# Placement of the den and turn_sums stages within a step of the cross-engine schedule, with the vector load table re-wrapped

A Trainium2 kernel in raw Bass, reviewed for correctness before it was run.

## The reference

~~~python
import numpy as np
import jax
import jax.numpy as jnp
def _softmax(x, axis=-1):
    return jax.nn.softmax(x, axis=axis)
def _gelu(x):
    return jax.nn.gelu(x, approximate=True)
def _silu(x):
    return jax.nn.silu(x)
def _sigmoid(x):
    return jax.nn.sigmoid(x)
def _layernorm(x, axis=-1, eps=1e-05):
    m = jnp.mean(x, axis=axis, keepdims=True)
    v = jnp.var(x, axis=axis, keepdims=True)
    return (x - m) / jnp.sqrt(v + eps)
def _scatter_add(tgt, idx, src, axis=0):
    return tgt.at[idx].add(src)
def _segment_sum(src, seg, n):
    return jax.ops.segment_sum(src, seg, n)
kernel_name = 'mk_conv_attn_hybrid_d2_conv_nchw512_r4_e61d72'
def setup_inputs(seed: int=0):
    np.random.seed(seed)
    _w = jnp.asarray
    def _rec_inputs():
        import jax
        import jax.numpy as jnp
        _gk = jax.random.key(seed)
        x = -0.0003929 + 0.9999 * jax.random.normal(jax.random.fold_in(_gk, 1), (32, 128, 32, 32), jnp.float32)
        return x
    x = _rec_inputs()
    def _L0_conv_setup():
        import jax, jax.numpy as jnp
        import numpy as np
        GROUPS = 8
        N_HEADS = 1
        EPS = 1e-05
        def group_norm(x, gamma, beta):
            B, C, H, W = x.shape
            xg = x.reshape(B, GROUPS, C // GROUPS, H, W)
            mu = xg.mean(axis=(2, 3, 4), keepdims=True)
            var = xg.var(axis=(2, 3, 4), keepdims=True)
            xn = ((xg - mu) * jax.lax.rsqrt(var + EPS)).reshape(B, C, H, W)
            return xn * gamma[None, :, None, None] + beta[None, :, None, None]
        key = jax.random.key(seed)
        ks = jax.random.split(key, 7)
        C = 128
        B, H, W = (32, 32, 32)
        s_in = 1.0 / np.sqrt(C)
        return {'x': jax.random.normal(ks[0], (B, C, H, W), dtype=jnp.float32), 'norm_w': jnp.ones((C,), dtype=jnp.float32), 'norm_b': jnp.zeros((C,), dtype=jnp.float32), 'qkv_w': jax.random.uniform(ks[1], (3 * C, C), jnp.float32, -s_in, s_in), 'qkv_b': jax.random.uniform(ks[2], (3 * C,), jnp.float32, -s_in, s_in), 'proj_w': jax.random.uniform(ks[3], (C, C), jnp.float32, -s_in, s_in), 'proj_b': jax.random.uniform(ks[4], (C,), jnp.float32, -s_in, s_in)}
    _L0_conv_all = _L0_conv_setup()
    _L0_conv_in = {k: v for k, v in _L0_conv_all.items() if k in ('norm_w', 'norm_b', 'qkv_w', 'qkv_b', 'proj_w', 'proj_b')}
    del _L0_conv_all
    def _L1_attn_setup():
        import jax, jax.numpy as jnp
        import numpy as np
        S, R, DH = (8, 2, 16)
        key = jax.random.key(seed)
        ks = jax.random.split(key, 7)
        b, n, dim = (2, 512, 128)
        def w(k, i, o):
            return jax.random.normal(k, (i, o), dtype=jnp.float32) / np.sqrt(i)
        return {'x': jax.random.normal(ks[0], (b, n, dim), dtype=jnp.float32), 'wq_s': w(ks[1], dim, S * DH), 'wk_s': w(ks[2], dim, S * DH), 'wv_r': w(ks[3], dim, R * DH), 'wq_r': w(ks[4], dim, S * DH), 'wk_ret': w(ks[5], DH, DH), 'w_out': w(ks[6], S * DH, dim)}
    _L1_attn_all = _L1_attn_setup()
    _L1_attn_in = {k: v for k, v in _L1_attn_all.items() if k in ('wq_s', 'wk_s', 'wv_r', 'wq_r', 'wk_ret', 'w_out')}
    del _L1_attn_all
    def _L1_ffn_setup():
        import jax, jax.numpy as jnp
        import numpy as np
        BLOCK = 16
        NF4_TABLE = jnp.array([-1.0, -0.6961928009986877, -0.5250730514526367, -0.39491748809814453, -0.28444138169288635, -0.18477343022823334, -0.09105003625154495, 0.0, 0.07958029955625534, 0.16093020141124725, 0.24611230194568634, 0.33791524171829224, 0.44070982933044434, 0.5626170039176941, 0.7229568362236023, 1.0], dtype=jnp.float32)
        def _dequant_nf4(qidx, scales):
            w = NF4_TABLE[qidx].reshape(-1, BLOCK) * scales[:, None]
            return w.reshape(qidx.shape)
        key = jax.random.key(seed)
        k1, k2, k3, k4 = jax.random.split(key, 4)
        x = jax.random.normal(k1, (4, 2048, 128), dtype=jnp.float32)
        qidx = jax.random.randint(k2, (128, 128), 0, 16, dtype=jnp.int32)
        scales = jax.random.uniform(k3, (1024,), dtype=jnp.float32)
        W = jax.random.normal(k4, (128, 128), dtype=jnp.float32) * (1.0 / np.sqrt(512.0))
        return {'x': x, 'qidx': qidx, 'scales': scales, 'W': W}
    _L1_ffn_all = _L1_ffn_setup()
    _L1_ffn_in = {k: v for k, v in _L1_ffn_all.items() if k in ('qidx', 'scales', 'W')}
    del _L1_ffn_all
    return {'x': x, 'L0_conv_norm_w': _L0_conv_in['norm_w'], 'L0_conv_norm_b': _L0_conv_in['norm_b'], 'L0_conv_qkv_w': _L0_conv_in['qkv_w'], 'L0_conv_qkv_b': _L0_conv_in['qkv_b'], 'L0_conv_proj_w': _L0_conv_in['proj_w'], 'L0_conv_proj_b': _L0_conv_in['proj_b'], 'L1_attn_wq_s': _L1_attn_in['wq_s'], 'L1_attn_wk_s': _L1_attn_in['wk_s'], 'L1_attn_wv_r': _L1_attn_in['wv_r'], 'L1_attn_wq_r': _L1_attn_in['wq_r'], 'L1_attn_wk_ret': _L1_attn_in['wk_ret'], 'L1_attn_w_out': _L1_attn_in['w_out'], 'L1_ffn_qidx': _L1_ffn_in['qidx'], 'L1_ffn_scales': _L1_ffn_in['scales'], 'L1_ffn_W': _L1_ffn_in['W']}
def reference(x, L0_conv_norm_w, L0_conv_norm_b, L0_conv_qkv_w, L0_conv_qkv_b, L0_conv_proj_w, L0_conv_proj_b, L1_attn_wq_s, L1_attn_wk_s, L1_attn_wv_r, L1_attn_wq_r, L1_attn_wk_ret, L1_attn_w_out, L1_ffn_qidx, L1_ffn_scales, L1_ffn_W):
    import jax
    import jax.numpy as jnp
    def _L0_conv_ref(x, norm_w, norm_b, qkv_w, qkv_b, proj_w, proj_b):
        import jax, jax.numpy as jnp
        import numpy as np
        GROUPS = 8
        N_HEADS = 1
        EPS = 1e-05
        def group_norm(x, gamma, beta):
            B, C, H, W = x.shape
            xg = x.reshape(B, GROUPS, C // GROUPS, H, W)
            mu = xg.mean(axis=(2, 3, 4), keepdims=True)
            var = xg.var(axis=(2, 3, 4), keepdims=True)
            xn = ((xg - mu) * jax.lax.rsqrt(var + EPS)).reshape(B, C, H, W)
            return xn * gamma[None, :, None, None] + beta[None, :, None, None]
        B, C, H, W = x.shape
        h = group_norm(x, norm_w, norm_b)
        qkv = jnp.einsum('bchw,oc->bohw', h, qkv_w) + qkv_b[None, :, None, None]
        q, k, v = jnp.split(qkv, 3, axis=1)
        to_tok = lambda t: t.reshape(B, C, H * W).transpose(0, 2, 1)
        q, k, v = (to_tok(q), to_tok(k), to_tok(v))
        scale = (C // N_HEADS) ** (-0.5)
        attn = jax.nn.softmax(jnp.einsum('bnc,bmc->bnm', q, k) * scale, axis=-1)
        out = jnp.einsum('bnm,bmc->bnc', attn, v)
        out = out.transpose(0, 2, 1).reshape(B, C, H, W)
        out = jnp.einsum('bchw,oc->bohw', out, proj_w) + proj_b[None, :, None, None]
        return x + out
    def _L1_attn_ref(x, wq_s, wk_s, wv_r, wq_r, wk_ret, w_out):
        import jax, jax.numpy as jnp
        import numpy as np
        S, R, DH = (8, 2, 16)
        b, n, dim = x.shape
        scale = DH ** (-0.5)
        sq = (x @ wq_s).reshape(b, n, S, DH).transpose(0, 2, 1, 3) * scale
        sk = (x @ wk_s).reshape(b, n, S, DH).transpose(0, 2, 1, 3)
        rv = (x @ wv_r).reshape(b, n, R, DH).transpose(0, 2, 1, 3)
        search_sim = jnp.einsum('bsid,bsjd->bsij', sq, sk)
        search_attn = jax.nn.softmax(search_sim, axis=-1)
        retrieved = jnp.einsum('bsij,brjd->bsird', search_attn, rv)
        rq = (x @ wq_r).reshape(b, n, S, DH).transpose(0, 2, 1, 3) * scale
        rk = retrieved @ wk_ret
        retrieval_sim = jnp.einsum('bsid,bsird->bsir', rq, rk)
        retrieval_attn = jax.nn.softmax(retrieval_sim, axis=-1)
        out = jnp.einsum('bsir,bsird->bsid', retrieval_attn, retrieved)
        out = out.transpose(0, 2, 1, 3).reshape(b, n, S * DH)
        return out @ w_out
    def _L1_ffn_ref(x, qidx, scales, W):
        import jax, jax.numpy as jnp
        import numpy as np
        BLOCK = 16
        NF4_TABLE = jnp.array([-1.0, -0.6961928009986877, -0.5250730514526367, -0.39491748809814453, -0.28444138169288635, -0.18477343022823334, -0.09105003625154495, 0.0, 0.07958029955625534, 0.16093020141124725, 0.24611230194568634, 0.33791524171829224, 0.44070982933044434, 0.5626170039176941, 0.7229568362236023, 1.0], dtype=jnp.float32)
        def _dequant_nf4(qidx, scales):
            w = NF4_TABLE[qidx].reshape(-1, BLOCK) * scales[:, None]
            return w.reshape(qidx.shape)
        w_lora = _dequant_nf4(qidx, scales)
        y = jnp.einsum('bsd,od->bso', x, w_lora)
        out = jnp.einsum('bsd,od->bso', y, W)
        return out
    def _gn(v, G=32, eps=1e-05):
        B_, C_, H_, W_ = v.shape
        g = v.reshape(B_, G, C_ // G, H_, W_)
        m = jnp.mean(g, axis=(2, 3, 4), keepdims=True)
        s = jnp.var(g, axis=(2, 3, 4), keepdims=True)
        return ((g - m) / jnp.sqrt(s + eps)).reshape(v.shape)
    def _ln_c(v, eps=1e-06):
        m = jnp.mean(v, axis=1, keepdims=True)
        s = jnp.var(v, axis=1, keepdims=True)
        return (v - m) / jnp.sqrt(s + eps)
    def _ln_t(v, eps=1e-05):
        m = jnp.mean(v, axis=-1, keepdims=True)
        s = jnp.var(v, axis=-1, keepdims=True)
        return (v - m) / jnp.sqrt(s + eps)
    def _to_tokens(v):
        B_, C_, H_, W_ = v.shape
        return v.reshape(B_, C_, H_ * W_).transpose(0, 2, 1)
    def _from_tokens(t, like):
        B_, C_, H_, W_ = like.shape
        return t.transpose(0, 2, 1).reshape(B_, C_, H_, W_)
    x = _L0_conv_ref(x, L0_conv_norm_w, L0_conv_norm_b, L0_conv_qkv_w, L0_conv_qkv_b, L0_conv_proj_w, L0_conv_proj_b)
    t = _to_tokens(x)
    t = t + _L1_attn_ref(_ln_t(t), L1_attn_wq_s, L1_attn_wk_s, L1_attn_wv_r, L1_attn_wq_r, L1_attn_wk_ret, L1_attn_w_out)
    t = t + _L1_ffn_ref(_ln_t(t), L1_ffn_qidx, L1_ffn_scales, L1_ffn_W)
    x = _from_tokens(t, x)
    return x
_drawn_inputs = setup_inputs
def setup_inputs(seed=0):
    import zlib
    import numpy as np
    out = dict(_drawn_inputs(seed))
    spreads = {'L0_conv_norm_w': (1.0, 0.6), 'L0_conv_norm_b': (0.0, 0.1)}
    factors = {'L1_attn_wq_r': 7.628, 'L1_attn_wk_ret': 7.477}
    for name, (base, spread) in spreads.items():
        noise = np.random.default_rng([zlib.crc32(name.encode()), seed]).standard_normal(out[name].shape)
        drawn = base * np.exp(spread * noise) if base else spread * noise
        out[name] = jnp.asarray(drawn.astype(out[name].dtype))
    for name, factor in factors.items():
        out[name] = (out[name] * factor).astype(out[name].dtype)
    return out
~~~

## The kernel before

This version passed the check below.

Parts that the change does not touch are left out, as marked.

~~~python
from contextlib import ExitStack
import numpy as np
import concourse.bass as bass
from concourse import mybir
F32 = mybir.dt.float32
F32R = mybir.dt.float32r
I32 = mybir.dt.int32
ALU = mybir.AluOpType
ACT = mybir.ActivationFunctionType
AXIS = mybir.AxisListType
P = 128
HALF = 512
HEADS = 8
HEAD_DIM = 16
RETRIEVERS = 2
PAIRS = HEADS // 2
GROUP = 4
QUAD = 32
GROUPS_L0 = 8
EPS = 1e-5
EXP_ARG_MAX = 80.0
NF4 = [-1.0, -0.6961928009986877, -0.5250730514526367, -0.39491748809814453, -0.28444138169288635,
       -0.18477343022823334, -0.09105003625154495, 0.0, 0.07958029955625534, 0.16093020141124725,
       0.24611230194568634, 0.33791524171829224, 0.44070982933044434, 0.5626170039176941,
       0.7229568362236023, 1.0]
NF4_BLOCK = 16
VECTOR_LINKS = 61
BANKS = 7
VECTOR_LOAD = {"turn_sums": 0.3, "gate_arg": 3, "retrieve": 3, "out1": 3.5, "ffn": 2, "ln2_stats": 1.5, "ln1_stats": 1.5,
               "ln1_apply": 0.3, "ln2_apply": 0.3, "q0": 2.2, "k0": 2.2, "q1": 2, "k1": 2, "x_tokens": 2,
               "value0": 1.2, "max0": 2, "hold_tokens": 1, "take_tokens": 1, "norm_stats": 2, "norm_means": 1, "norm_moments": 1,
               "norm_group_mean": 1, "norm_apply": 1.7}
LAST_STEP_LOAD = 5
TENSOR_LOAD = {"den": 1.8, "turn_sums": 0.9, "rqk": 1.7, "mixed_channels": 0.9, "out1": 1.7, "ln2_channels": 0.9,
               "ffn": 1.7, "result": 0.9, "score0": 0.9, "value0": 1.75, "ln1_channels": 0.9, "q1": 1.7, "k1": 1.7,
               "rv": 1.7, "q0": 1.7, "k0": 1.7, "v0": 1.7, "max0": 0.45, "x_tokens": 0.9, "max_rows0": 0.9,
               "max_rows1": 0.45, "values": 0.95}
VALUES_AT = 0.3
SCORES_AT = 0.08
SCORES_SPREAD = 0.14
AHEAD = {"TAIL": -1, "HEAD": 0, "FRONT": 1, "NEXT": 2}
def banks_of(stage):
    return {
        "norm_group_mean": 1, "norm_group_var": 1, "q0": 2, "k0": 2, "v0": 2, "max0": 2, "max_rows0": 2,
        "score0": 1, "x_tokens": 2, "value0": 1, "ln1_channels": 2, "q1": 2, "k1": 2, "rv": 1,
        "scores": 1, "max1": 1, "max_rows1": 1, "rqk": 2, "den": 1, "turn_sums": 2, "mixed_channels": 2, "out1": 2,
        "ln2_channels": 2, "ffn": 2, "result": 2,
    }.get(stage, 0)
def schedule():
    steps = [[] for _ in range(32)]
    def put(step, image, stage, arg=0):
        steps[step].append((image, stage, arg))
    for phase in range(4):
        start = 8 * ((phase + 1) % 4)
        image = "HEAD" if phase < 3 else "TAIL"
        put(start + 1, image, "evict_u", phase)
        put(start + 1, image, "den", phase)
        turn = start + (2 if phase == 3 else 3)
        put(turn, image, "turn_sums", phase)
        put(turn, image, "gate_arg", phase)
        put(turn + 1, image, "gate", phase)
        put(turn + 1, image, "retrieve", phase)
    put(1, "HEAD", "take_values")
    put(3, "HEAD", "rqk")
    put(4, "TAIL", "mixed_channels")
    put(5, "TAIL", "out1")
    put(5, "TAIL", "ln2_stats")
    for n in range(4):
        put(7 + n // 2, "TAIL", "ln2_apply", n)
        put(18, "FRONT", "ln1_apply", n)
    put(9, "TAIL", "ln2_channels")
    put(10, "TAIL", "ffn")
    put(12, "TAIL", "result")
    put(13, "HEAD", "take_tokens")
    for n, step in enumerate((29, 30, 30, 31, 31, 0, 0, 1, 8, 9, 10, 11, 11, 12, 12, 13)):
        put(step, "NEXT" if step > 16 else "FRONT", "score0", n)
    for n, step in enumerate((2, 4, 6, 7, 13, 14, 15, 16)):
        put(step, "FRONT", "value0", n)
    put(16, "FRONT", "ln1_stats")
    put(19, "FRONT", "ln1_channels")
    put(20, "FRONT", "q1")
    put(21, "FRONT", "k1")
    put(22, "FRONT", "hold_tokens")
    put(23, "FRONT", "rv")
    put(15, "NEXT", "norm_stats")
    put(16, "NEXT", "norm_means")
    put(16, "NEXT", "norm_moments")
    put(18, "NEXT", "norm_group_mean")
    put(19, "NEXT", "norm_group_var")
    put(20, "NEXT", "norm_apply")
    put(21, "NEXT", "q0")
    put(22, "NEXT", "k0")
    put(24, "NEXT", "v0")
    for n, step in enumerate((23, 23, 23, 24, 24, 25, 26, 26)):
        put(step, "NEXT", "max0", n)
    put(26, "NEXT", "x_tokens")
    put(28, "NEXT", "max_rows0")
    in_turn = []
    for phase in range(4):
        eight = range(8 * phase, 8 * phase + 8)
        ahead = (phase + 1) % 4
        image = "HEAD" if ahead else "FRONT"
        load = [sum(VECTOR_LOAD.get(stage, 0) for _, stage, _ in steps[step]) for step in eight]
        load[7] += LAST_STEP_LOAD
        count = [0] * 8
        for _ in range(32):
            least = min(range(8), key=lambda n: load[n] + count[n])
            count[least] += 1
        first = 0
        for n, step in enumerate(eight):
            maxima = [(image, "max1", (ahead, use)) for use in range(first, first + count[n])]
            first += count[n]
            early = [other for other in steps[step] if other[1] in ("gate", "evict_u", "take_values")]
            placed = [(0.0, one) for one in early]
            total = sum(TENSOR_LOAD.get(stage, 0) for _, stage, _ in steps[step]) or 1
            at = 0.0
            for one in steps[step]:
                if one[1] == "max_rows0":
                    placed.append((0.95, one))
                elif one[1] == "ln1_apply":
                    placed.append((0.1 + 0.22 * one[2], one))
                elif one[1] == "ln2_apply":
                    placed.append(((0.5, 0.65, 0.15, 0.35)[one[2]], one))
                elif one not in early:
                    placed.append((at / total, one))
                    at += TENSOR_LOAD.get(one[1], 0)
            behind = ("HEAD", "values", step - 1) if step else ("TAIL", "values", 31)
            placed.append((VALUES_AT if n else 0.02, behind))
            placed += [(SCORES_AT + SCORES_SPREAD * m, ("HEAD", "scores", (step, m))) for m in range(4)]
            end = 0.75 if n == 7 else 1.0
            placed += [(end * (m + 0.5) / len(maxima), one) for m, one in enumerate(maxima)]
            if n == 7:
                placed.append((0.85, (image, "max_rows1", ahead)))
            in_turn.append([one for _, one in sorted(placed, key=lambda item: item[0])])
    return in_turn
class Banks:
    def __init__(self):
        self.taken = 0
        self.looped = 0
    def take(self):
        bank, before = self.taken % BANKS, self.taken // BANKS + self.looped
        self.taken += 1
        return bank, before
    def skip(self, stage):
        self.taken += banks_of(stage)
class Links:
    def __init__(self, sem):
        self.sem = sem
        self.count = 0
        self.looped = 0
    def next(self):
        self.count += 1
        return self.count + self.looped
def wait(engine, sem, value):
    if not isinstance(value, int) or value > 0:
        engine.wait_ge(sem, value)
def in_order(engine, steps, images, stages, banks=None, links=None, first=None):
    def image_of(b, kinds):
        if first:
            first(b)
        for step in steps:
            for kind, stage, arg in step:
                if kind in kinds:
                    if stage in stages:
                        stages[stage](b + AHEAD[kind], arg)
                    elif banks:
                        banks.skip(stage)
    image_of(-2, ("NEXT",))
    image_of(-1, ("FRONT", "NEXT"))
    image_of(0, ("HEAD", "FRONT", "NEXT"))
    banks_per_image = sum(banks_of(stage) for step in steps for _, stage, _ in step)
    assert banks_per_image % BANKS == 0
    before = links.count if links else 0
    with engine.Fori(1, images - 2) as b:
        if banks:
            banks.looped = (b - 1) * (banks_per_image // BANKS)
        if links:
            links.looped = (b - 1) * VECTOR_LINKS
        image_of(b, tuple(AHEAD))
    if links:
        assert links.count - before == VECTOR_LINKS, links.count - before
        links.looped = (images - 4) * VECTOR_LINKS
    if banks:
        banks.looped = (images - 4) * (banks_per_image // BANKS)
    image_of(images - 2, ("HEAD", "TAIL", "FRONT"))
    image_of(images - 1, ("HEAD", "TAIL"))
    image_of(images, ("TAIL",))
def build(nc, x, norm_w, norm_b, qkv_w, qkv_b, proj_w, proj_b, wq_s, wk_s, wv_r, wq_r, wk_ret, w_out,
          qidx, scales, ffn_w, y):
    images, _, height, width = x.shape
    tokens = height * width
    tiles = tokens // P
    halves = tokens // HALF
    tiles_per_half = HALF // P
    scale0 = float(P) ** -0.5
    scale1 = float(HEAD_DIM) ** -0.5
    ring = 4
    phases = (HEADS // GROUP) * halves
    steps_per_image = phases * tiles
    adds = tiles - 2
    uses_per_phase = GROUP * tiles_per_half * halves
    stack_incs = 16 * 3 * 3 * (PAIRS // 2)
    x_dram = x.rearrange("b c h w -> b c (h w)")
    y_dram = y.rearrange("b c h w -> b c (h w)")
    with ExitStack() as ctx:
        def sb(name, shape, dtype=F32):
            return ctx.enter_context(nc.sbuf_tensor(name, shape, dtype))
        def psum(name, shape):
            return ctx.enter_context(nc.psum_tensor(name, shape, F32))
        def sem(name):
            return ctx.enter_context(nc.semaphore(name))
        ps_u = psum("ps_u", [P, HALF])
        ps_bank = psum("ps_bank", [P, BANKS, HALF])
        ident = sb("ident", [P, P])
        group_mean = sb("group_mean", [P, P])
        ones = sb("ones", [P, P])
        first_row = sb("first_row", [P, P], F32R)
        p0 = sb("p0", [P, tiles, HALF])
        setup_tiles = p0[:, :, :].rearrange("p a (b n) -> p (a b) n", n=P)
        qkv_rows = setup_tiles[:, 0:3, :]
        proj_rows, ffn_rows, wq_r_sb, wk_ret_blocks = (setup_tiles[:, n, :] for n in range(3, 7))
        bias_v, proj_bias, q_value, lora, lora_part = (setup_tiles[:, n, :] for n in range(7, 12))
        q_index = setup_tiles[:, 12, :].bitcast(I32)
        turned = setup_tiles[:, 13:17, :]
        qk_w = sb("qk_w", [P, 2, P])
        value_w = sb("value_w", [P, P])
        token_bias = sb("token_bias", [P, P])
        gate_w = sb("gate_w", [P, P])
        ffn_w_sb = sb("ffn_w_sb", [P, P])
        wq_sb = sb("wq_sb", [P, P])
        wk_sb = sb("wk_sb", [P, P])
        wv_r_sb = sb("wv_r_sb", [P, RETRIEVERS * HEAD_DIM])
        wv_sb = sb("wv_sb", [P, 4, QUAD])
        w_out_sb = sb("w_out_sb", [P, P])
        norm_cols = sb("norm_cols", [P, 2])
        qkv_bias = sb("qkv_bias", [P, 3])
        block_scale = sb("block_scale", [P, P // NF4_BLOCK])
        minus_half = sb("minus_half", [P, 8])
        x_sb = sb("x_sb", [P, tokens])
        stat0 = sb("stat0", [P, 2, 6])
        moment0 = sb("moment0", [P, 12])
        work = sb("work", [P, tokens])
        q_hi, q_lo, k_hi, k_lo = ([sb(f"{name}{layer}", [P, tokens], F32R) for layer in range(2)]
                                  for name in ("q_hi", "q_lo", "k_hi", "k_lo"))
        v0 = sb("v0", [P, tiles, P + 1])
        den0 = sb("den0", [P, tiles])
        t_front = sb("t_front", [P, tiles, P])
        t_held = sb("t_held", [P, tiles, P])
        t_core = sb("t_core", [P, tiles, P])
        stat1 = sb("stat1", [P, 2, tiles, 6])
        moment1 = sb("moment1", [P, 8, tiles])
        channels = sb("channels", [P, tokens])
        q_stack = sb("q_stack", [P, PAIRS, tokens], F32R)
        k_stack = sb("k_stack", [P, HEADS, tokens], F32R)
        rv_next = sb("rv_next", [P, tiles, QUAD])
        rv = sb("rv", [P, tiles, QUAD])
        rqk = sb("rqk", [P, tiles, P])
        p1 = sb("p1", [P, ring, GROUP, HALF])
        p_sum = sb("p_sum", [P, GROUP, HALF])
        u_sb = sb("u_sb", [P, HALF])
        den_sb = sb("den_sb", [P, HALF])
        u_tok = sb("u_tok", [P, tiles_per_half, GROUP, QUAD])
        den_tok = sb("den_tok", [P, tiles_per_half * GROUP])
        small = sb("small", [P, 6, tiles_per_half * GROUP])
        prod = sb("prod", [P, 2, tiles_per_half * GROUP, HEAD_DIM])
        work_tok = work[:, :].rearrange("p (i c) -> p i c", c=P)
        start_mark = sb("start_mark", [P, 2])
        part_dev = sb("part_dev", [P, 2 * halves])
        max_part0 = sb("max_part0", [P, tiles, halves])
        max_cols0 = sb("max_cols0", [P, tiles, QUAD])
        max_row0 = sb("max_row0", [P, tokens], F32R)
        max_part1 = sb("max_part1", [P, tiles_per_half, GROUP, halves])
        max_cols1 = sb("max_cols1", [P, tiles_per_half, QUAD])
        mixed = sb("mixed", [P, tiles, P])
        out_sb = sb("out_sb", [P, tokens])
        weights_loaded = sem("weights_loaded")
        blocks_zeroed = sem("blocks_zeroed")
        pool_ready = sem("pool_ready")
        pool_link = sem("pool_link")
        turned_filled = sem("turned_filled")
        turned_ready = sem("turned_ready")
        folded_filled = sem("folded_filled")
        dve_setup = sem("dve_setup")
        weights_ready = sem("weights_ready")
        with nc.Block() as block:
            @block.sync
            def _(sp):
                loads = [
                    (qkv_rows, qkv_w.rearrange("(t o) c -> o t c", o=P)),
                    (proj_rows, proj_w), (ffn_rows, ffn_w), (wq_r_sb, wq_r),
                    (wq_sb[:, :], wq_s), (wk_sb[:, :], wk_s), (wv_r_sb[:, :], wv_r),
                    (w_out_sb[:, :], w_out), (q_index, qidx),
                    (block_scale[:, :], scales.rearrange("(o k) -> o k", o=P)),
                    (norm_cols[:, 0:1], norm_w.rearrange("(c a) -> c a", a=1)),
# ... lines 295 to 387 left out
        def all_images():
# ... lines 389 to 425 left out
            maxed = [sem(f"maxed{n}") for n in range(2)]
            max_ready = [sem(f"max{n}_ready") for n in range(2)]
            max_row_ready = [sem(f"max_row{n}_ready") for n in range(2)]
            stacked = [sem(f"stacked{n}") for n in range(2)]
            def sync_program(sp):
# ... lines 431 to 434 left out
                def stack(b, group):
                    sp.wait_ge(lo_ready[1], 2 * halves * (b + 1))
                    wait(sp, p1_ready, GROUP * (steps_per_image * (b - 1) + (group + 1) * steps_per_image // 2))
                    for pair in range(group * PAIRS // 2, (group + 1) * PAIRS // 2):
                        for part, (q_part, k_part) in enumerate(((q_hi, k_hi), (q_hi, k_lo), (q_lo, k_hi))):
# ... lines 440 to 442 left out
                            for n in range(2):
                                at, row = pair * QUAD + n * HEAD_DIM, part * QUAD + n * HEAD_DIM
                                sp.dma_start(k_stack[row:row + HEAD_DIM, 2 * pair + n, :].bitcast(F32),
                                             k_part[1][at:at + HEAD_DIM, :].bitcast(F32))\
                                  .then_inc(stacked[group], 16)
                def store(b):
# ... lines 449 to 473 left out
            def gpsimd_program(pool):
# ... lines 475 to 495 left out
                in_order(pool, steps, images, {"values": add_weights, "norm_group_var": rstd(0),
                                               "ln1_stats": rstd(1), "ln2_stats": rstd(2)})
            def tensor_program(pe):
                banks = Banks()
                readers = []
                uses_before = []
                def open_bank(reader, value, *awaited):
                    bank, _ = banks.take()
                    if len(readers) >= BANKS and not any(readers[-BANKS][0] is sem for sem in awaited):
                        pe.wait_ge(*readers[-BANKS])
                    readers.append((reader, value))
                    return ps_bank[:, bank, :], bank_filled[bank]
                def first_of_image(b):
                    looped = not isinstance(b, int)
                    if looped or b == 0:
                        uses_before.append(len(readers))
                    if looped or b == images - 2:
                        image_0 = readers[slice(*uses_before)]
                        for reader, value in image_0[-BANKS:]:
                            each = sum(other is reader for other, _ in image_0)
                            readers.append((reader, value + (b - 1) * each))
                def group_mean_of(b, arg):
                    pe.wait_ge(moments_ready, b + 1)
# ... lines 519 to 534 left out
                def project_tokens(weight, source, ready, count, reader):
                    def stage(b, arg):
                        pe.wait_ge(ready, count * (b + 1))
                        for half in range(halves):
                            out, filled = open_bank(reader, halves * b + half + 1, ready)
                            for i in range(tiles_per_half):
                                at = half * HALF + i * P
                                last = pe.matmul(out[:, i * P:(i + 1) * P], source[:, at:at + P], weight,
                                                 start=True, stop=True)
                            last.then_inc(filled, 1)
# ... lines 545 to 552 left out
                def turn(source, ready, count, reader):
# ... lines 554 to 561 left out
                    return stage
                def max0(b, i):
                    if i == 0:
                        pe.wait_ge(lo_ready[0], 2 * halves * (b + 1))
# ... lines 566 to 578 left out
                def score0(b, n):
# ... lines 580 to 587 left out
                    pe.matmul(out, k_lo[0][:, keys], q_hi[0][:, queries], start=False, stop=True).then_inc(filled, 1)
                def value0(b, query_tile):
                    awaited = ()
                    if query_tile % tiles_per_half == 0:
# ... lines 592 to 595 left out
                    out, filled = open_bank(value0_added, tiles * b + query_tile + 1, *awaited)
                    at = query_tile % tiles_per_half * P
                    for key_tile in range(tiles):
                        last = pe.matmul(out[:, 0:P + 1], p0[:, key_tile, at:at + P], v0[:, key_tile, :],
                                         start=(key_tile == 0), stop=(key_tile == tiles - 1))
                    last.then_inc(filled, 1)
                def max1(b, arg):
# ... lines 603 to 606 left out
                    i, n, half = use // (GROUP * halves), use // halves % GROUP, use % halves
                    head, at = group * GROUP + n, (q_half * tiles_per_half + i) * P
                    out, filled = open_bank(maxed[1], uses_per_phase * (phases * b + phase) + use + 1)
                    pe.matmul(out, q_stack[0:3 * QUAD, head // 2, at:at + P],
                              k_stack[0:3 * QUAD, head, half * HALF:(half + 1) * HALF],
                              start=True, stop=True).then_inc(filled, 1)
# ... lines 613 to 631 left out
                def sum_values(b, step):
# ... lines 633 to 642 left out
                    last.then_inc(values_done, 1)
                def den(b, phase):
                    pe.wait_ge(p1_summed, adds * (phases * b + phase + 1))
                    out, filled = open_bank(den_evicted, phases * b + phase + 1)
                    last_weights = p1[:, (phase * tiles + tiles - 1) % ring, :, :]
                    for source in (p_sum, last_weights):
# ... lines 649 to 651 left out
                        last.then_inc(p_sum_used if source is p_sum else filled, 1)
                def turn_sums(b, phase):
                    for source, ready, reader in ((u_sb, u_evicted, u_tok_ready), (den_sb, den_evicted, den_tok_ready)):
                        pe.wait_ge(ready, phases * b + phase + 1)
# ... lines 656 to 659 left out
                stages = {
                    "norm_group_mean": group_mean_of, "norm_group_var": group_var_of,
                    "q0": project(qk_w[:, 0, :], work, h_ready, 1, lo_ready[0], 2 * halves, 0),
                    "k0": project(qk_w[:, 1, :], work, h_ready, 1, lo_ready[0], 2 * halves, halves),
                    "v0": project_tokens(value_w[:, :], work, h_ready, 1, v0_ready),
                    "max0": max0, "max_rows0": max_rows0, "score0": score0,
                    "x_tokens": turn(x_sb[:, :].rearrange("c (i n) -> c i n", n=P), x_loaded, 16, x_used),
                    "value0": value0,
                    "ln1_channels": turn(work_tok, normed_ready[0], 4, channels_ready[0]),
                    "q1": project(wq_sb[:, :], channels, channels_ready[0], halves, lo_ready[1], 2 * halves, 0),
                    "k1": project(wk_sb[:, :], channels, channels_ready[0], halves, lo_ready[1], 2 * halves, halves),
                    "rv": project_values,
                    "max1": max1, "max_rows1": max_rows1,
                    "rqk": project_tokens(gate_w[:, :], channels, channels_ready[0], halves, rqk_ready),
                    "scores": scores, "values": sum_values, "den": den, "turn_sums": turn_sums,
                    "mixed_channels": turn(mixed, mixed_ready, phases, channels_ready[1]),
                    "out1": project_tokens(w_out_sb[:, :], channels, channels_ready[1], halves, out1_added),
                    "ln2_channels": turn(work_tok, normed_ready[1], 4, channels_ready[2]),
                    "ffn": project_tokens(ffn_w_sb[:, :], channels, channels_ready[2], halves, result_ready),
                    "result": turn(t_core, result_ready, halves, out_ready),
                }
                in_order(pe, steps, images, stages, banks, first=first_of_image)
            def scalar_program(act):
# ... lines 683 to 694 left out
                def upper_part(to, layer):
                    def stage(b, arg):
# ... lines 697 to 699 left out
                        for half in range(halves):
                            bank = read_bank()
                            at = slice(half * HALF, (half + 1) * HALF)
                            bias = 0.0 if layer else qkv_bias[:, (0 if to is q_hi[0] else 1):(1 if to is q_hi[0] else 2)]
                            act.activation(to[:, at], bank, ACT.Identity, bias=bias)\
                               .then_inc(hi_ready[layer], 1)
                    return stage
# ... lines 707 to 744 left out
                def weights(b, arg):
                    step, n = arg
                    done = steps_per_image * b + step
                    if n == 0:
                        wait(act, values_done, done - ring + 1)
                        phase, key_tile = divmod(step - ring, tiles)
                        if key_tile <= adds:
                            wait(act, p1_summed, adds * (phases * b + phase) + max(key_tile, 1))
                        else:
                            wait(act, den_evicted, phases * b + phase + 1)
                    act.activation(p1[:, step % ring, n, :], read_bank(), ACT.Exp, scale=scale1)\
                       .then_inc(p1_ready, 1)
                def evict_u(b, phase):
                    act.wait_ge(values_done, tiles * (phases * b + phase + 1))
                    act.copy(u_sb[:, :], ps_u[:, :]).then_inc(u_evicted, 1)
                def den(b, phase):
                    act.copy(den_sb[:, :], read_bank()).then_inc(den_evicted, 1)
                def turn_sums(b, phase):
                    bank = read_bank()
                    wait(act, mixed_ready, phases * b + phase)
# ... lines 765 to 776 left out
                stages = {
                    "q0": upper_part(q_hi[0], 0), "k0": upper_part(k_hi[0], 0),
                    "v0": halves_to(v0_part, v0_ready), "score0": score0,
                    "ln1_channels": halves_to(channels_part, channels_ready[0]),
                    "q1": upper_part(q_hi[1], 1), "k1": upper_part(k_hi[1], 1),
                    "rv": rv_values,
                    "max_rows0": max_rows0, "max_rows1": max_rows1, "take_values": take_values,
                    "ln1_apply": normalise(0, t_front), "ln2_apply": normalise(1, t_core),
                    "rqk": halves_to(rqk_part, rqk_ready), "den": den,
                    "scores": weights, "evict_u": evict_u, "turn_sums": turn_sums, "gate": gate,
                    "mixed_channels": halves_to(channels_part, channels_ready[1]),
                    "ln2_channels": halves_to(channels_part, channels_ready[2]), "result": result,
                }
                in_order(act, steps, images, stages, banks)
            def vector_program(dve):
# ... lines 792 to 795 left out
                def mark(instruction):
                    instruction.then_inc(links.sem, 1)
                    marked.append(links.next())
                def settle():
                    dve.wait_ge(links.sem, marked[-1])
# ... lines 801 to 805 left out
                m0 = moment0
                def norm_stats(b, arg):
                    dve.wait_ge(x_loaded, 16 * (b + 1))
                    for half in range(halves):
# ... lines 810 to 812 left out
                parts = 2 * halves
                def norm_means(b, arg):
                    settle()
                    dve.tensor_reduce(m0[:, 2:3], spreads, AXIS.XY, ALU.add)
# ... lines 817 to 819 left out
                    mark(dve.tensor_scalar(dev, means, m0[:, 0:1], None, ALU.subtract))
                def norm_moments(b, arg):
                    settle()
                    link(dve.tensor_tensor(part_dev[:, :], part_dev[:, :], part_dev[:, :], ALU.mult))
                    link(dve.tensor_reduce(m0[:, 4:5], part_dev[:, :], AXIS.X, ALU.add))
                    link(dve.tensor_scalar(m0[:, 4:5], m0[:, 4:5], 1.0 / parts, None, ALU.mult))
                    dve.scalar_tensor_tensor(out=m0[:, 1:2], in0=m0[:, 2:3], scalar=1.0 / tokens, in1=m0[:, 4:5],
                                             op0=ALU.mult, op1=ALU.add).then_inc(moments_ready, 1)
                def norm_group_mean(b, arg):
                    bank = read_bank()
                    dve.tensor_copy(m0[:, 9:11], bank[:, 0:2]).then_inc(mean_read, 1)
# ... lines 831 to 833 left out
                def norm_group_var(b, arg):
                    bank = read_bank()
                    dve.scalar_tensor_tensor(out=m0[:, 7:8], in0=bank[:, 0:1], scalar=EPS, in1=m0[:, 10:11],
                                             op0=ALU.add, op1=ALU.add).then_inc(var_ready[0], 1)
                def norm_apply(b, arg):
                    dve.wait_ge(rstd_ready[0], b + 1)
                    link(dve.tensor_tensor(m0[:, 6:7], m0[:, 8:9], norm_cols[:, 0:1], ALU.mult))
# ... lines 841 to 844 left out
                def lower_part(hi, lo, layer):
                    def stage(b, arg):
                        order = 0 if hi is q_hi[layer] else halves
                        for half in range(halves):
                            bank = read_bank()
                            dve.wait_ge(hi_ready[layer], 2 * halves * b + order + half + 1)
                            at = slice(half * HALF, (half + 1) * HALF)
                            if layer:
                                last = dve.tensor_tensor(lo[:, at], bank, hi[:, at].bitcast(F32), ALU.subtract)
                            else:
                                bias = qkv_bias[:, 0:1] if hi is q_hi[0] else qkv_bias[:, 1:2]
                                last = dve.scalar_tensor_tensor(out=lo[:, at], in0=bank, scalar=bias,
                                                                in1=hi[:, at].bitcast(F32), op0=ALU.add,
                                                                op1=ALU.subtract)
                            last.then_inc(lo_ready[layer], 1)
                    return stage
                def max0(b, i):
                    for half in range(halves):
                        dve.tensor_reduce(max_part0[:, i, half:half + 1], read_bank(), AXIS.X, ALU.max)\
                           .then_inc(maxed[0], 1)
                    if i == tiles - 1:
                        dve.wait_ge(maxed[0], halves * tiles * (b + 1))
                        dve.tensor_reduce(max_cols0[:, :, 0], max_part0[:, :, :], AXIS.X, ALU.max, negate=True)\
                           .then_inc(max_ready[0], 1)
                def max1(b, arg):
                    phase, use = arg
                    i, n, half = use // (GROUP * halves), use // halves % GROUP, use % halves
                    dve.tensor_reduce(max_part1[:, i, n, half:half + 1], read_bank(), AXIS.X, ALU.max)\
                       .then_inc(maxed[1], 1)
                    if use == uses_per_phase - 1:
                        dve.wait_ge(maxed[1], uses_per_phase * (phases * b + phase + 1))
                        dve.tensor_reduce(max_cols1[:, :, 0:GROUP], max_part1[:, :, :, :], AXIS.X, ALU.max,
                                          negate=True).then_inc(max_ready[1], 1)
                def x_tokens(b, arg):
                    for half in range(halves):
                        bank = read_bank()
                        at = slice(half * tiles_per_half, (half + 1) * tiles_per_half)
                        dve.tensor_tensor(t_front[:, at, :], bank.rearrange("p (i c) -> p i c", c=P),
                                          token_bias[:, :].unsqueeze(1).broadcast_to([P, tiles_per_half, P]),
                                          ALU.add).then_inc(x_used, 1)
                def value0(b, i):
                    if i == 0:
                        dve.wait_ge(x_used, halves * (b + 1))
# ... lines 888 to 909 left out
                def layer_norm_shift(n):
# ... lines 911 to 917 left out
                    return stage
                def turn_sums(b, phase):
                    banks.take()
                    bank = read_bank()
                    den_rows = bank.rearrange("p (m r) -> p m r", r=QUAD)[:, :, 0]
                    dve.tensor_copy(den_tok[:, :], den_rows).then_inc(den_tok_ready, 1)
                def gate_arg(b, phase):
                    group, half = divmod(phase, halves)
                    if phase == 0:
# ... lines 927 to 937 left out
                    dve.tensor_scalar(small[:, 2, :], small[:, 1, :], -scale1, EXP_ARG_MAX, ALU.mult, ALU.min)\
                       .then_inc(gate_arg_ready, 1)
                def retrieve(b, phase):
                    group, half = divmod(phase, halves)
                    dve.wait_ge(gate_exp_ready, phases * b + phase + 1)
# ... lines 943 to 959 left out
                def add_bank(ready):
                    def stage(b, arg):
                        for half in range(halves):
                            bank = read_bank()
                            at = slice(half * tiles_per_half, (half + 1) * tiles_per_half)
                            dve.tensor_tensor(t_core[:, at, :], t_core[:, at, :],
                                              bank.rearrange("p (i c) -> p i c", c=P), ALU.add).then_inc(ready, 1)
                            if ready is out1_added:
# ... lines 968 to 974 left out
                    return stage
                def hold_tokens(b, arg):
                    link(dve.tensor_copy(t_held[:, :, :], t_front[:, :, :]))
                def take_tokens(b, arg):
                    wait(dve, out_ready, halves * b)
                    link(dve.tensor_copy(t_core[:, :, :], t_held[:, :, :]))
                stages = {
                    "norm_stats": norm_stats, "norm_means": norm_means,
                    "norm_moments": norm_moments, "norm_group_mean": norm_group_mean,
                    "norm_group_var": norm_group_var, "norm_apply": norm_apply,
                    "q0": lower_part(q_hi[0], q_lo[0], 0), "k0": lower_part(k_hi[0], k_lo[0], 0),
                    "q1": lower_part(q_hi[1], q_lo[1], 1), "k1": lower_part(k_hi[1], k_lo[1], 1),
                    "max0": max0, "max1": max1,
                    "x_tokens": x_tokens, "value0": value0,
                    "ln1_stats": layer_norm_stats(0), "ln1_apply": layer_norm_shift(0),
                    "ln2_stats": layer_norm_stats(1), "ln2_apply": layer_norm_shift(1),
                    "turn_sums": turn_sums, "gate_arg": gate_arg, "retrieve": retrieve, "out1": add_bank(out1_added),
                    "ffn": add_bank(result_ready), "hold_tokens": hold_tokens,
                    "take_tokens": take_tokens,
                }
                in_order(dve, steps, images, stages, banks, links)
# ... lines 996 to 1012 left out
_INS = ["x", "L0_conv_norm_w", "L0_conv_norm_b", "L0_conv_qkv_w", "L0_conv_qkv_b", "L0_conv_proj_w",
        "L0_conv_proj_b", "L1_attn_wq_s", "L1_attn_wk_s", "L1_attn_wv_r", "L1_attn_wq_r", "L1_attn_wk_ret",
        "L1_attn_w_out", "L1_ffn_qidx", "L1_ffn_scales", "L1_ffn_W"]
def kernel(**inputs):
# ... lines 1017 to 1020 left out
    for name in _INS:
        a = np.ascontiguousarray(inputs[name])
        arrays[f"in_{name}"] = a
        args.append(nc.dram_tensor(f"in_{name}", a.shape, mybir.dt.from_np(a.dtype), kind="ExternalInput").ap())
    shape = inputs["x"].shape
    args.append(nc.dram_tensor("out_y", shape, F32, kind="ExternalOutput").ap())
# ... lines 1027 to 1030 left out
~~~

## The change

The GpSimd, TensorE, ScalarE and VectorE programs follow one order produced by `schedule()`. The change moves the denominator matmuls (`den`) and the transposes of the sums (`turn_sums`) to at least 0.35 of the way through their step, behind that step's `values` stage and the first score matmuls. TensorE then feeds the exponentials before it turns to work whose inputs ScalarE or GpSimd may still be finishing. The `VECTOR_LOAD` edit only re-wraps lines.

~~~diff
--- before.py
+++ after.py
@@ -25,12 +25,12 @@
        0.7229568362236023, 1.0]
 NF4_BLOCK = 16
 VECTOR_LINKS = 61
 BANKS = 7
-VECTOR_LOAD = {"turn_sums": 0.3, "gate_arg": 3, "retrieve": 3, "out1": 3.5, "ffn": 2, "ln2_stats": 1.5, "ln1_stats": 1.5,
-               "ln1_apply": 0.3, "ln2_apply": 0.3, "q0": 2.2, "k0": 2.2, "q1": 2, "k1": 2, "x_tokens": 2,
-               "value0": 1.2, "max0": 2, "hold_tokens": 1, "take_tokens": 1, "norm_stats": 2, "norm_means": 1, "norm_moments": 1,
-               "norm_group_mean": 1, "norm_apply": 1.7}
+VECTOR_LOAD = {"turn_sums": 0.3, "gate_arg": 3, "retrieve": 3, "out1": 3.5, "ffn": 2, "ln2_stats": 1.5,
+               "ln1_stats": 1.5, "ln1_apply": 0.3, "ln2_apply": 0.3, "q0": 2.2, "k0": 2.2, "q1": 2, "k1": 2,
+               "x_tokens": 2, "value0": 1.2, "max0": 2, "hold_tokens": 1, "take_tokens": 1, "norm_stats": 2,
+               "norm_means": 1, "norm_moments": 1, "norm_group_mean": 1, "norm_apply": 1.7}
 LAST_STEP_LOAD = 5
 TENSOR_LOAD = {"den": 1.8, "turn_sums": 0.9, "rqk": 1.7, "mixed_channels": 0.9, "out1": 1.7, "ln2_channels": 0.9,
                "ffn": 1.7, "result": 0.9, "score0": 0.9, "value0": 1.75, "ln1_channels": 0.9, "q1": 1.7, "k1": 1.7,
                "rv": 1.7, "q0": 1.7, "k0": 1.7, "v0": 1.7, "max0": 0.45, "x_tokens": 0.9, "max_rows0": 0.9,
@@ -120,8 +120,11 @@
                 elif one[1] == "ln1_apply":
                     placed.append((0.1 + 0.22 * one[2], one))
                 elif one[1] == "ln2_apply":
                     placed.append(((0.5, 0.65, 0.15, 0.35)[one[2]], one))
+                elif one[1] in ("den", "turn_sums"):
+                    placed.append((max(at / total, 0.35), one))
+                    at += TENSOR_LOAD[one[1]]
                 elif one not in early:
                     placed.append((at / total, one))
                     at += TENSOR_LOAD.get(one[1], 0)
             behind = ("HEAD", "values", step - 1) if step else ("TAIL", "values", 31)
~~~

## The check

The check is the build for the chip, then a run in the instruction-level simulator with its race detector on. The run must end, and the outputs must be finite and agree with the reference within bounds. The ways it can end:

A. it passes
B. a data race: two accesses to the same memory (SBUF, PSUM or DRAM) that nothing orders, a PSUM bank conflict among them
C. a semaphore race: a wait that different increments can meet, or an increment or clear that is not ordered with a wait and can change what the wait sees
D. deadlock or hang: instructions wait on each other for ever, whether the build finds the cycle, the simulator stops, or the run times out
E. NaN or inf turns up in an output or on the way
F. wrong values: finite, but they differ from the reference by more than the check allows
G. a read of memory that was never written or still holds another tile's data, or an access out of bounds
H. the build refuses the kernel: no space, an operand or instruction that the hardware rules do not allow, or a check of the builder such as low-precision accumulation
I. the chip stops the program with an error

## The review, before the run

The diff changes only positions in one list, so the main risk is order. `in_order` walks the same list on GpSimd, TensorE, ScalarE and VectorE. A stage that waits for a later stage on its own engine can never be released.

**Load table.** The keys and values of `VECTOR_LOAD` are the same before and after. The distribution of `max1` does not move.

**Banks and links.** Each image holds the same set of stages. `banks_per_image % BANKS == 0` and the count of 61 links therefore still hold. Takes and skips follow the shared order on every engine, so bank numbers agree.

**den (steps 9, 17, 25, 1).**
- It now sits at 0.35, behind `values` at 0.3.
- `evict_u` stays at 0.0, so the next phase's first `values` can still get its evicted `ps_u`.
- ScalarE `weights` needs `den_evicted` only when slot 3 of `p1` is reused, two steps later (8p+11).
- GpSimd's first add into `p_sum` for the new phase comes with `values` of key tile 1, one step later. It is judged from the count `adds = tiles - 2`, because the body is not shown.
- PE `turn_sums` waits for `den_evicted` in a later step.
- No consumer lies between the old and the new position, so this half is safe.

**turn_sums against gate_arg.** `gate_arg` is put in the same step, right after `turn_sums`. It is not covered by the new branch and still gets `at / total`. Formerly `turn_sums` stood at `at0/total` and `gate_arg` at `(at0+0.9)/total`, always later. Now `turn_sums` is clamped to 0.35 while `gate_arg` is not. The four steps work out as follows:
- Step 27: total 0.9, `gate_arg` at 1.0. Order kept.
- Step 19: `turn_sums` 0.9 + `ln1_channels` 0.9 = 1.8, `gate_arg` at 0.5. Order kept.
- Step 11: `turn_sums` 0.9 + two `score0` at 0.9 = 2.7, `gate_arg` at 0.333. It now precedes `turn_sums` at 0.35.
- Step 2: `turn_sums` 0.9 + `value0` 1.75 = 2.65, `gate_arg` at 0.340. It also precedes `turn_sums`.

**What that does on VectorE.** In the vector program, `turn_sums` is what writes the denominators: `dve.tensor_copy(den_tok[:, :], den_rows).then_inc(den_tok_ready, 1)`. `gate_arg` forms the gate argument from `u_tok` and the denominators. Its middle is not shown.

The Trainium skill's VectorE page says that a read after a write on this engine is not safe without a semaphore. This kernel waits on its own increments elsewhere, as in `dve.wait_ge(maxed[0], ...)` and `dve.wait_ge(x_used, ...)`. `gate_arg` very likely waits for `den_tok_ready >= phases * b + phase + 1`.

At image 0, phase 0, step 11, that is a wait for 1 while the semaphore is 0. The only increment is a later instruction in the same VectorE queue, so VectorE stops for good. `max1` banks are then no longer read. PE blocks in `open_bank` within seven banks, and ScalarE and GpSimd follow.

The `u_tok_ready` wait alone would not hang. PE and ScalarE can reach `turn_sums` with only a few banks open, and the `mixed_ready` wait of phase 0, image 0 is for zero.

**If `den_tok_ready` is not awaited.** `gate_arg` would read `den_tok` before its first write in image 0. That gives NaN or an unwritten read, and stale denominators in later images. It would still fail.

**Earlier trouble.** Images -2 and -1 run no HEAD or TAIL stage. In image 0, steps 0 to 10 contain only the moved `den` of step 9, which is safe. Step 2's inverted pair is TAIL and first runs in the loop. Step 11 of image 0 comes first.

**Shapes, dtypes, numerics.** These are untouched.

The least trustworthy place is the new `elif one[1] in ("den", "turn_sums")` clamp, set against the unclamped position of `gate_arg` in steps 11 and 2.

A 1%, B 2%, C 1%, D 83%, E 5%, F 3%, G 4%, H 0.5%, I 0.5%.

Forecast: D

## The result

The version deadlocked.

~~~text
DeadlockException: Deadlock detected!
simulate(): machine quiescent with 42 timeline(s) still parked — deadlock:
  core 0 I-1796: parked on DeviceAcquire { device: Engine { engine: PE, component: WAIT_STAGE }, role: OTHER, parts: DeviceParts { mask: 65535, mode: 0 } }
  core 0 I-1796: parked on SemWait { wait: SyncWait { sync_type: semaphore, id: 121, ant_name: Some("den_tok_ready"), wait_mode: sem_ge_imm, wait_value: Some(1), wait_reg: None }, receive_overhead_ns: 29 }
  core 0 I-1798: parked on DeviceAcquire { device: Engine { engine: PE, component: WAIT_STAGE }, role: OTHER, parts: DeviceParts { mask: 65535, mode: 0 } }
  core 0 I-1800: parked on DeviceAcquire { device: Engine { engine: PE, component: WAIT_STAGE }, role: OTHER, parts: DeviceParts { mask: 65535, mode: 0 } }
  core 0 I-1801: parked on DeviceAcquire { device: Engine { engine: PE, component: WAIT_STAGE }, role: OTHER, parts: DeviceParts { mask: 65535, mode: 0 } }
  core 0 I-1802: parked on DeviceAcquire { device: Engine { engine: PE, component: WAIT_STAGE }, role: OTHER, parts: DeviceParts { mask: 65535, mode: 0 } }
  core 0 I-1803: parked on DeviceAcquire { device: Engine { engine: PE, component: WAIT_STAGE }, role: OTHER, parts: DeviceParts { mask: 65535, mode: 0 } }
  core 0 I-1805: parked on DeviceAcquire { device: Engine { engine: PE, component: WAIT_STAGE }, role: OTHER, parts: DeviceParts { mask: 65535, mode: 0 } }
  core 0 I-1806: parked on DeviceAcquire { device: Engine { engine: PE, component: WAIT_STAGE }, role: OTHER, parts: DeviceParts { mask: 65535, mode: 0 } }
  core 0 I-1816: parked on DeviceAcquire { device: Engine { engine: PE, component: ISSUE_QUEUE }, role: OTHER, parts: DeviceParts { mask: 65535, mode: 0 } }
  core 0 I-277: parked on SemWait { wait: SyncWait { sync_type: semaphore, id: 136, ant_name: Some("lo1_ready"), wait_mode: sem_ge_imm, wait_value: Some(8), wait_reg: None }, receive_overhead_ns: 0 }
  core 0 I-530: parked on SemWait { wait: SyncWait { sync_type: semaphore, id: 149, ant_name: Some("p1_ready"), wait_mode: sem_ge_imm, wait_
~~~

## The repair

A later version passed the same check. Against the failing version:

~~~diff
--- before.py
+++ after.py
@@ -115,19 +115,19 @@
             total = sum(TENSOR_LOAD.get(stage, 0) for _, stage, _ in steps[step]) or 1
             at = 0.0
             for one in steps[step]:
                 if one[1] == "max_rows0":
                     placed.append((0.95, one))
                 elif one[1] == "ln1_apply":
                     placed.append((0.1 + 0.22 * one[2], one))
                 elif one[1] == "ln2_apply":
                     placed.append(((0.5, 0.65, 0.15, 0.35)[one[2]], one))
-                elif one[1] in ("den", "turn_sums"):
+                elif one[1] == "den":
                     placed.append((max(at / total, 0.35), one))
                     at += TENSOR_LOAD[one[1]]
                 elif one not in early:
                     placed.append((at / total, one))
                     at += TENSOR_LOAD.get(one[1], 0)
             behind = ("HEAD", "values", step - 1) if step else ("TAIL", "values", 31)
             placed.append((VALUES_AT if n else 0.02, behind))
             placed += [(SCORES_AT + SCORES_SPREAD * m, ("HEAD", "scores", (step, m))) for m in range(4)]
             end = 0.75 if n == 7 else 1.0
~~~

## Why

The fault is the pair `elif one[1] in ("den", "turn_sums"):` and `placed.append((max(at / total, 0.35), one))`. They move `turn_sums` to 0.35 at the earliest. `gate_arg`, the stage put right after it in the same step, keeps `at / total`.

**Arithmetic for step 11 (phase 0).** The stages are `turn_sums` 0.9, `gate_arg` 0 and two `score0` of 0.9, so the total is 2.7. `gate_arg` lands at 0.9 / 2.7 = 0.333, ahead of `turn_sums` at 0.35. Step 2 inverts too (0.9 / 2.65 = 0.340), but that pair is TAIL and does not run in image 0. In steps 19 and 27 `gate_arg` lands at 0.5 and 1.0 and stays behind.

**Code order on VectorE.** The waiter, `gate_arg`, now stands first. The holder, `turn_sums`, stands after it and carries the only `den_tok_ready` increment shown: `dve.tensor_copy(den_tok[:, :], den_rows).then_inc(den_tok_ready, 1)`. So `gate_arg` waits for an instruction behind it in its own queue.

**Tracing the message.** TensorE is parked on `den_tok_ready` with value 1, which fits `pe.wait_ge(*readers[-BANKS])` for the first denominator bank. The load tables give three `max1` in each of steps 11 and 12. By `banks_of`, the banks opened after that bank in image 0 are:

- step 11: `scores` at 0.36 and 0.50, `max1` at 0.5, `score0` at 0.667, `max1` at 0.833;
- step 12: `scores` at 0.08, then `max1` at 0.167.

The last is the seventh, so it needs the denominator bank back.

The same count places VectorE. The sixth open needs the `u_tok_ready` bank, so ScalarE had delivered that. The third, `max1` at 0.5, needs the bank of the step's first `max1`, so VectorE had read that one. Its next stage in list order is `gate_arg`. TensorE had already issued the transposes for `turn_sums`, so VectorE was not waiting for a bank to fill. It was stopped in `gate_arg`.

TensorE therefore waits for VectorE, and VectorE waits for itself. The PE entries parked on `DeviceAcquire` are queued on that engine. The wait for `lo1_ready` 8 fits `sp.wait_ge(lo_ready[1], 2 * halves * (b + 1))` with `halves` 2 and b = 1. That is work that never comes, a consequence and not a cause.

**The repair.** `elif one[1] == "den":` is the whole repair. `turn_sums` falls back to the general branch, at 0.0 in steps 11 and 2, and again precedes `gate_arg`. This is a cure: the producer is back ahead of its consumer in the queue, and no wait was removed or weakened. The `den` clamp stays and the version passes, so moving `den` was harmless. The re-wrapped `VECTOR_LOAD` has the same values and nothing to do with it.

**Not settled.** The wait inside `gate_arg` is among the lines left out, and the message is cut off before any VectorE entry. That it names `den_tok_ready` is an inference from the order and from the one-line repair. Giving `gate_arg` the same clamp, appended after `turn_sums` so that the stable sort keeps the order, should also work; not run.

## On a chip

It would hang a chip as well. The Trainium skill's PSUM page says VectorE's queue is strict FIFO, so a wait for an increment that stands behind it in that queue is never met, and the skill's page on debugging hangs lists unsatisfiable semaphore waits as a cause of hangs. This rests on those pages and on the inferred wait in `gate_arg`; no chip run is shown.

## The review in hindsight

The review was right in letter and mechanism. The deciding step was to ask which stage shares a step with the moved one and is not clamped: "Now `turn_sums` is clamped to 0.35 while `gate_arg` is not." It then worked out all four steps with numbers instead of one typical step. Two of the four keep their order, so a single sample could have missed the inversion.

It also predicted the visible symptom, "PE blocks in `open_bank` within seven banks", and the message shows TensorE parked on `den_tok_ready`. It ruled out `u_tok_ready` as the holder, and the bank count agrees.

The hidden wait in `gate_arg` was marked as likely, and the other outcome was weighed if that wait were missing. No real flaw shows. Counting the `max1` stages of steps 11 and 12 would have named the exact bank where TensorE stops, but the forecast did not need it.

## What to carry to other kernels

When several engines walk one shared order, a stage that moves can fall behind a consumer of its result on the same engine, and if that consumer waits for the result, an in-order queue then waits for itself. If a sort key gets a lower bound, list every stage that consumes the moved stage's output and compare the new keys in every step, because only some load totals may invert. The engine the message shows first may be a victim: count banks back from its wait to find where the silent engine stopped.
